# A change to a kernel

A Trainium2 kernel in raw Bass. Each change is traced through the code before it is run; then its result is given, and at the end why.

## The inputs

From the reference program:

~~~python
kernel_name = 'mk_vit_tower_d2_tok_img768_r4_0a89f5'
~~~

The reference program's inputs, by name, type and shape:

~~~text
x: float32 [8, 64, 112, 112]
L0_tok_W: float32 [192, 576]
L0_tok_b: float32 [192]
L0_attn_W_qkv: float32 [192, 576]
L0_attn_W_proj: float32 [192, 192]
L0_attn_b_proj: float32 [192]
L0_attn_temp: float32 [8, 1, 1]
L0_ffn_fc1_w: float32 [768, 192]
L0_ffn_fc1_b: float32 [768]
L0_ffn_fc2_w: float32 [192, 768]
L0_ffn_fc2_b: float32 [192]
L0_ffn_gate_pair: float32 [6, 2, 192]
L0_ffn_atom_in_w: float32 [5, 768, 192]
L0_ffn_atom_in_b: float32 [5, 768]
L0_ffn_atom_out_w: float32 [5, 192, 768]
L0_ffn_atom_out_b: float32 [5, 192]
L0_ffn_balance_bias: float32 [6, 2]
L1_attn_Wq: float32 [192, 192]
L1_attn_Wk: float32 [192, 192]
L1_attn_Wv: float32 [192, 192]
L1_attn_Wu: float32 [192, 192]
L1_attn_Wg: float32 [36, 192]
L1_attn_Wo: float32 [192, 192]
L1_attn_prior_mu: float32 [1, 1, 12, 16]
L1_attn_prior_log_tau: float32 [1, 1, 12, 1]
L1_ffn_ln_w: float32 [192]
L1_ffn_w_router: float32 [192, 16]
L1_ffn_wi: float32 [16, 192, 768]
L1_ffn_wo: float32 [16, 768, 192]
~~~

## The kernel

This version passes the check below. Parts that the changes do not touch are left out, as marked.

~~~python
from contextlib import ExitStack
import numpy as np
import concourse.bass as bass
from concourse import mybir
ALU = mybir.AluOpType
ACT = mybir.ActivationFunctionType
AX = mybir.AxisListType
F32 = mybir.dt.float32
U32 = mybir.dt.uint32
B, CIN, IMG = 8, 64, 112
D = 192
DH = D // 2
# ... lines 13 to 16 left out
NQ = NC // 4
# ... lines 18 to 30 left out
TPASS = 4
# ... lines 32 to 78 left out
def build_tower(nc, xin, packed, out, rows, wi, wo_e, nb=B):
    where, total = pack_columns()
    ctx = ExitStack()
    with ctx:
# ... lines 83 to 87 left out
        PS = ctx.enter_context(nc.psum_tensor("PS", [128, 8, 512], F32))
# ... lines 89 to 227 left out
        S = {n: sem(n) for n in (
# ... lines 229 to 233 left out
            "ot_done ot_out wo_done h3_ready rt_xh rt_turned rt_xt lg_done lg_out pick_ready slots_done xs_ready xo_ready res_ready out_written "
# ... lines 235 to 278 left out
        def pipelined(eng, lead_in, body, lead_out):
            lead_in()
            with eng.Fori(0, NQ - 1) as i:
                body(i)
            lead_out(NQ - 1)
        def hold(eng):
            eng.sem_inc(S["held"], 1)
# ... lines 286 to 363 left out
        def _(pe):
# ... lines 365 to 368 left out
            def turn(q, p, first=0):
                pe.wait_ge(S["xt_ready"], 2 * q + p + 1)
                pe.wait_ge(S["xh_ready"], 2 * q + p + 1)
                for j in range(2):
                    for k in range(2):
                        t = tr(PS[0:DH, first + p, (2 * k + j) * T:(2 * k + j + 1) * T],
                               xh[:, 2 * p + j, k * DH:(k + 1) * DH], ident[0:T, 0:T])
                t.then_inc(S["turned"], 1)
# ... lines 377 to 384 left out
            def fill(b, i):
                g = b * NQ + i
                pe.wait_ge(S["slots_kept"], g + 1)
                for c in range(4):
                    pe.wait_ge(S["pick_ready"], 4 * g + c + 1)
                    mm(PS[:, 6, 2 * D:2 * D + E], pick[:, c, :],
                       one(onehot[:, :, bass.ds(4 * i + c, 1)].rearrange("p e c -> p c e")),
                       start=c == 0, stop=c == 3, skip_group_check=True).then_inc(S["slots_done"], 1)
# ... lines 393 to 416 left out
            def conv_stage():
# ... lines 418 to 426 left out
                pipelined(pe, lambda: conv_quad(0), conv_next, lambda i: gram_of(0, i))
# ... lines 428 to 485 left out
                flat = onehot[:, :, :].rearrange("p e c -> p (e c)")
                mm(bank(4, T, E * NC), tri, flat, start=True, stop=True)
                pR.mark(mm(bank(5, T, E * NC), ones[0:T, 0:T], flat, start=True, stop=True), "sums")
            def front(b, after=None):
                if after is None:
                    chain_mirror(b)
                    chain_products(b)
                    chain_logits(b)
                    chain_projected(b)
                    chain_mixing(b)
                def stage_c(i, more):
                    q = b * (TPASS * NQ) + i
                    g = b * NQ + i
                    for p in range(2):
                        pe.wait_ge(S["xt_ready"], 2 * q + p + 3)
                        pe.wait_ge(S["h1_ready"], 2 * g + p + 1)
                        tile_pair(p, 6 + p, xT, mix, D).then_inc(S["mix_done"], 1)
                        if more:
                            turn(q + 1, p)
                for p in range(2):
                    turn(b * (TPASS * NQ), p)
                pe.wait_ge(dB.sem, dB.value(b, "mix"))
                hold(pe)
                for i in range(NQ):
                    stage_c(i, i < NQ - 1)
                def class_turned():
                    pe.wait_ge(dE.sem, dE.value(b, "xc"))
                    pe.wait_ge(S["gelu_done"], FT * (NQ * b + 1) + 4)
                    hold(pe)
                    for k in range(2):
                        m = tr(PS[0:DH, 5, k * NCLS:(k + 1) * NCLS], xc[:, k * DH:(k + 1) * DH],
                               ident[0:NCLS, 0:NCLS])
                    pE.mark(m, "turned")
                def class_hidden():
                    pe.wait_ge(aE.sem, aE.value(b, "xcT"))
                    pe.wait_ge(S["atoms_in"], 16)
                    for half in range(2):
                        for k in range(2):
                            for j in range(4):
                                at, n = (8 * j + 4 * half) * 128, 512 if j + half < 4 else 256
                                m = mm(PS[CP * j:CP * j + CP, 4 + half, 0:n], xcT[:, k, :],
                                       halves["atom_in"][:, k, at:at + n], start=k == 0, stop=k == 1)
                    pE.mark(m, "hidden")
                def class_back():
                    pe.wait_ge(aE.sem, aE.value(b, "hidT"))
                    for t in range(8):
                        p = 128 if t < 6 else 96
                        m = tr(PS[:, 4 + t // 4, (t % 4) * 128:(t % 4) * 128 + p],
                               chT[0:p, t // 4, (t % 4) * 128:(t % 4 + 1) * 128], ident[0:p, 0:p])
                    pE.mark(m, "back")
                def class_flags():
                    pe.wait_ge(dE.sem, dE.value(b, "diag1"))
                    pe.wait_ge(S["gelu_done"], FT * (NQ * b + 2) + 3)
                    pE.mark(mm(bank(4, 128, 2 * NCLS), ones[0:NCLS, :], cdiag[:, :, :].rearrange("p a n -> p (a n)"),
                               start=True, stop=True), "flags")
                def class_out(half):
                    if half == 0:
                        pe.wait_ge(dE.sem, dE.value(b, "sel"))
                    pe.wait_ge(S["gelu_done"], FT * (NQ * b + 3 + 2 * half) + 4)
                    pe.wait_ge(S["piece_in"], 16 * (2 * b + half) + 16)
                    hold(pe)
                    first, end = half * PIECE, (half + 1) * PIECE
                    for t in range(first, end):
                        j = t % 4
                        m = mm(PS[CP * j:CP * j + NCLS, 5, 0:D], csel[:, t // FT, t % FT, :], atom_out[:, t - first, :],
                               start=t < first + 4, stop=t >= end - 4)
                    pE.mark(m, "out" if half else "out0")
                def fc1_of(i, freed=lambda: None):
                    q = b * (TPASS * NQ) + NQ + i
                    g = b * NQ + i
                    pe.wait_ge(S["xt_ready"], 2 * q + 4)
                    for f in range(FT):
                        if f == 2:
                            freed()
                        if f >= 4:
                            pe.wait_ge(S["gelu_done"], FT * g + f - 3)
                        for k in range(2):
                            m = mm(PS[:, 2 + f % 4, 0:4 * T], halves["fc1"][:, k, f * 128:(f + 1) * 128],
                                   xT[:, k, :, :].rearrange("p c t -> p (c t)"), start=k == 0, stop=k == 1)
                        m.then_inc(S["fc1_done"], 1)
# ... lines 566 to 578 stand in the diff
                                       start=k == 0, stop=k == FT - 1)
                        m.then_inc(S["patches_done"], 1)
                def ordered():
                    if after is not None:
                        pe.wait_ge(dR.sem, dR.value(after, "prio"))
                        hold(pe)
                def hidden_read():
                    pe.wait_ge(dE.sem, dE.value(b, "pre"))
                    hold(pe)
                def flags_read():
                    pe.wait_ge(dE.sem, dE.value(b, "flags"))
                    hold(pe)
                def first_half_read():
                    pe.wait_ge(dE.sem, dE.value(b, "out3"))
                    hold(pe)
                def second_half_read():
                    pe.wait_ge(dE.sem, dE.value(b, "res"))
                    hold(pe)
                    if after is not None:
                        pe.wait_ge(S["h2_ready"], 2 * (b * NQ + NQ - 1) + 1)
                        fill(after, NQ - 2)
                def filled(i):
                    if after is not None:
                        fill(after, i)
                def results_added():
                    if after is not None:
                        pe.wait_ge(S["h1_ready"], 2 * NQ * b + 2 * NQ + 2)
                        hold(pe)
                        last_turned(after)
                turn_next(-1)
                fc1_of(0, results_added)
                if after is not None:
                    pe.wait_ge(S["gelu_done"], FT * NQ * b + 3)
                    hold(pe)
                    last_logits(after)
                turn_next(0)
                fc2_of(0)
                if after is not None:
                    route_sums(after)
                fc1_of(1, ordered)
                turn_next(1)
                class_turned()
                class_hidden()
                filled(0)
                fc2_of(1)
                class_back()
                fc1_of(2, hidden_read)
                turn_next(2)
                class_flags()
                filled(1)
                fc2_of(2)
                fc1_of(3, flags_read)
                turn_next(3)
                class_out(0)
                filled(2)
                fc2_of(3)
                fc1_of(4, first_half_read)
                turn_next(4)
                filled(3)
                fc2_of(4)
                fc1_of(5)
                turn_next(5)
                class_out(1)
                filled(4)
# ... lines 643 to 649 stand in the diff
                    for p in range(2):
                        pe.wait_ge(S["xt_ready"], 2 * q + p + 3)
                        pe.wait_ge(S["ug_out"], 2 * g + p + 1)
                        tile_pair(p, 2 + p, xT, halves["wug"], GU).then_inc(S["ug_done"], 1)
                        if more:
                            turn(q + 1, p)
                    pe.wait_ge(S["uprod_done"], g + 1)
                    for c in range(4):
                        pe.wait_ge(S["ug_out"], 2 * g + c // 2 + 3)
                        mm(bank(4 + c, T, D), tri, ug[:, c, 0:D], start=True, stop=False)
# ... lines 660 to 666 stand in the diff
                    conv_first(b + 1)
                pe.wait_ge(dG.sem, dG.value(b, "max"))
                pG.mark(tr(bank(2, HL, T), smax[:, :], ident[0:T, 0:T]), "maxT")
                pe.wait_ge(dG.sem, dG.value(b, "diag"))
                pG.mark(mm(bank(3, T, HL), ones[0:HL, 0:T], sdiag[:, :], start=True, stop=True), "max")
                pe.wait_ge(aG.sem, aG.value(b, "exp"))
                for k in range(2):
                    part = es[:, k * HL:(k + 1) * HL, :].rearrange("p h c -> p (h c)")
                    mm(bank(4 + k, T, HL * NC), tri, part, start=True, stop=True)
                    m = mm(bank(6 + k, T, HL * NC), ones[0:T, 0:T], part, start=True, stop=True)
                pG.mark(m, "sums")
                pe.wait_ge(aG.sem, aG.value(b, "state0"))
                pe.wait_ge(dG.sem, dG.value(b, "ga"))
                zero_sums()
                def head(i, c):
                    q = b * (TPASS * NQ) + 3 * NQ + i
                    g = b * NQ + i
                    pe.wait_ge(S["xt_ready"], 2 * q + c // 2 + 3)
                    if c == 0:
                        pe.wait_ge(S["xt_ready"], 2 * q + 4)
                    if c == 2:
                        pe.wait_ge(S["o_out"], 4 * g + 1)
                    for k in range(2):
                        m = mm(bank(2 + c, T, 2 * D), xT[:, k, c, :], halves["wqkv"][:, k, 0:2 * D],
                               start=k == 0, stop=k == 1)
                    m.then_inc(S["qk_done"], 1)
                    for k in range(2):
                        m = mm(PS[0:T, (6, 0)[c // 2], (c % 2) * D:(c % 2 + 1) * D], xT[:, k, c, :],
                               halves["wqkv"][:, k, 2 * D:3 * D], start=k == 0, stop=k == 1)
                    if c % 2 == 1:
                        m.then_inc(S["v_done"], 1)
                def turn_part(c, n, bk):
                    for k in range(3):
                        t = tr(PS[:, bk, k * T:(k + 1) * T],
                               qk[:, c, n * HL + 4 * k:n * HL + 4 * k + 4, :].rearrange("p h d -> p (h d)"),
                               ident[0:T, 0:T])
                    return t
                def turn_routed(n, p):
                    router_turn(b, n, p, 6, xh)
                def logits(n, x=xT):
                    router_logits(b, n, 6, x)
                def turn_keys(i, c):
                    g = b * NQ + i
                    pe.wait_ge(S["qk_ready"], 4 * g + c + 5)
                    if c == 0:
                        pe.wait_ge(S["v_out"], 2 * g + 1)
                    elif c == 1:
                        pe.wait_ge(S["kt_out"], 4 * g + 1)
                    else:
                        pe.wait_ge(S["qt_out"], 4 * g + c)
                    turn_part(c, 1, 6).then_inc(S["kt_done"], 1)
                def turn_queries(i, c, routed=False):
                    g = b * NQ + i
                    if c and routed:
                        pe.wait_ge(S["rt_xt"], 2 * (g - 2) + c - 1)
                        hold(pe)
                    elif c:
                        pe.wait_ge(S["kt_out"], 4 * g + c + 1)
                    turn_part(c, 0, 6 if c else 1).then_inc(S["qt_done"], 1)
                def turn_outputs(i, p, last=False):
                    g = b * NQ + i
                    pe.wait_ge(S["oln_ready"], 2 * g + p + 1)
                    if p:
                        pe.wait_ge(S["ot_out"], 2 * g + 1)
                    else:
                        pe.wait_ge(*((S["o_out"], 4 * g + 5) if last else (S["qt_out"], 4 * g + 5)))
                    for j in range(2):
                        for k in range(2):
                            m = tr(PS[0:DH, 1, (2 * k + j) * T:(2 * k + j + 1) * T],
                                   osum[:, 2 * p + j, k * DH:(k + 1) * DH], ident[0:T, 0:T])
                    m.then_inc(S["ot_done"], 1)
                def project_outputs(i, p, last=False):
                    g = b * NQ + i
                    pe.wait_ge(S["ot_out"], 2 * g + p + 1)
                    if not last and p == 0:
                        pe.wait_ge(S["v_out"], 2 * g + 4)
                    tile_pair(p, p, oT, halves["wo"], D).then_inc(S["wo_done"], 1)
                def scores(i, c):
                    g = b * NQ + i
                    pe.wait_ge(S["kt_out"], 4 * g + c + 1)
# ... lines 747 to 801 left out
                def turn_pair(i, p):
                    q = b * (TPASS * NQ) + 3 * NQ + i
                    if p:
                        pe.wait_ge(S["xt_ready"], 2 * q + 3)
                    turn(q, p, first=6 - p)
# ... lines 807 to 926 left out
        def _(act):
# ... lines 928 to 990 left out
            def front(b, after=None):
                if after is None:
                    chain_norm(b)
                    chain_exp(b)
                def first_normal(i, p):
                    q = b * (TPASS * NQ) + i
# ... lines 997 to 1003 left out
                if after is not None:
# ... lines 1005 to 1009 left out
                def mixed(i):
                    for p in range(2):
                        pair_out(b * (TPASS * NQ) + i, p, p)
                        first_normal(i + 1, p)
                for i in range(NQ - 1):
                    mixed(i)
                    if after is not None and i == 0:
                        router_deviation(after, NQ - 1)
                    if after is not None and i == 3:
                        last_root(after)
                xt_out(b * (TPASS * NQ) + NQ - 1)
# ... lines 1021 to 1024 left out
                xt_out(b * (TPASS * NQ) + NQ)
                act.wait_ge(dC.sem, dC.value(b * NQ + NQ - 1, "keep"))
                deviations(1, aR2, slice(4, NC), "sd")
                def gelus(i, amid=lambda: None):
                    g = b * NQ + i
                    act.wait_ge(S["patches_done"], 2 * g + 2)
                    for f in range(FT):
                        if f == 2:
                            amid()
# ... lines 1034 to 1036 left out
                def turned_next(i):
                    xt_out(b * (TPASS * NQ) + NQ + i + 1)
                    left(i)
                def left(i):
                    if after is not None:
                        residual(after, i)
                gelus(0, (lambda: last_turned(after)) if after is not None else (lambda: None))
                if after is not None:
                    router_kept(after, NQ - 1, 4)
                turned_next(0)
                if after is not None:
# ... lines 1048 to 1052 left out
                if after is not None:
# ... lines 1054 to 1076 left out
                xt_out(b * (TPASS * NQ) + 2 * NQ)
                act.wait_ge(dD.sem, dD.value(b * NQ + NQ - 1, "keep"))
                deviations(2, aR3, slice(NC - 4, NC), "sd")
                def ug_to_sbuf(i, more):
# ... lines 1081 to 1088 left out
                    if more:
                        xt_out(b * (TPASS * NQ) + 2 * NQ + i + 1)
                pipelined(act, lambda: hold(act),
# ... lines 1092 to 1099 left out
            def back(b, more):
# ... lines 1101 to 1108 left out
                def normal(i, behind=None):
                    q = b * (TPASS * NQ) + 3 * NQ + i
                    if behind is not None:
                        act.wait_ge(S["rt_turned"], 2 * (b * NQ + behind) + 2)
                        act.wait_ge(S["x_kept"], b * NQ + behind + 2)
# ... lines 1114 to 1160 left out
                def stage_h(i, first=False, last=False, routed=False):
# ... lines 1162 to 1197 left out
                    if routed and not last:
                        normal(i + 1, behind=i - 2)
# ... lines 1200 to 1202 left out
                    if not last:
                        pair_out(b * (TPASS * NQ) + 3 * NQ + i + 1, 0, 6)
# ... lines 1205 to 1214 left out
                    if not last:
                        pair_out(b * (TPASS * NQ) + 3 * NQ + i + 1, 1, 6)
                act.wait_ge(dR3.sem, dR3.value(b, "nbias"))
                normal(0)
                for p in range(2):
                    pair_out(b * (TPASS * NQ) + 3 * NQ, p, 6)
# ... lines 1221 to 1268 left out
        def _(dve):
# ... lines 1270 to 1273 left out
            def two_ahead(prepare, body, first=0, last=lambda: None):
                for i in range(first, 2):
                    prepare(i)
                with dve.Fori(0, NQ - 2) as i:
                    body(i, lambda: prepare(i + 2))
                body(NQ - 2, lambda: None)
                body(NQ - 1, last)
# ... lines 1281 to 1316 left out
            def normalise(q, i, n, x=hx):
                for p in range(2):
                    dve.wait_ge(S["turned"], 2 * q + p + 1)
                    for c in (2 * p, 2 * p + 1):
                        m = ts(xh[:, c, :], one(ch(x, i, c)), one(ch(mv[n], i, c)[:, :, 0:1]), ch(rs[n], i, c),
                               ALU.subtract, ALU.mult)
                    m.then_inc(S["xh_ready"], 1)
# ... lines 1324 to 1339 left out
            def picks(b, i):
                for c in range(4):
                    dve.wait_ge(S["slots_done"], 4 * (b * NQ + i) + c + 1)
                    ts(pick[:, c, :], w("iota128"), ch(posx, i, c),
                       w("tokid")[:, bass.ds(b * NC + 4 * i + c, 1)], ALU.is_equal, ALU.mult)\
                        .then_inc(S["pick_ready"], 1)
# ... lines 1346 to 1355 left out
            def slots_sum(b):
                pair = slots[:, bass.ds(b // 2, 1), :].rearrange("p a e -> p (a e)")
                tt(pair, pair, PS[:, 6, 2 * D:2 * D + E], ALU.add).then_inc(S["slots_kept"], 1)
# ... lines 1359 to 1456 left out
                dR.mark(tt(rtmp[:, :, :], lg[:, :, :], spread(rmax[:, :], 1, E), ALU.subtract), "shift")
                dR.mark(tt(prio[:, :, :], lg[:, :, :], spread(rmax[:, :], 1, E), ALU.is_equal), "eq")
                settle(dR, b, "eq")
                dR.mark(stt(prio[:, :, :], prio[:, :, :], -1000.0, spread(w("iota128")[:, 0:E], 2, NC), ALU.mult, ALU.add),
                        "first")
                settle(dR, b, "first")
                dR.mark(red(posx[:, :], prio[:, :, :].rearrange("p e c -> p c e"), AX.X, ALU.min), "lowest")
                settle(dR, b, "lowest")
                dR.mark(tt(onehot[:, :, :], prio[:, :, :], spread(posx[:, :], 1, E), ALU.is_equal), "onehot")
            def route_prob(b):
                dve.wait_ge(aR.sem, aR.value(b, "exp"))
                dR.mark(red(prob[:, :], rtmp[:, :, :].rearrange("p e c -> p c e"), AX.X, ALU.add), "psum")
                settle(dR, b, "psum")
                dR.mark(nc.vector.reciprocal(prob[:, :], prob[:, :]), "prob")
                settle(dR, b, "prob")
                dR.mark(tt(prs[:, :], prob[:, :], rn[:, :], ALU.mult), "prs")
                dR.mark(cp(h[:, :, PROB], prob[:, :]), "keepp")
            def route_order(b):
                dve.wait_ge(pR.sem, pR.value(b, "sums"))
                flat = [t[:, :, :].rearrange("p e c -> p (e c)") for t in (prio, rtmp, onehot)]
                dR.mark(nc.vector.tensor_tensor_scan(flat[0], w("reset")[:, 0:E * NC], bank(5, T, E * NC), 0.0,
                                                     ALU.mult, ALU.add), "scan")
                settle(dR, b, "scan")
                dR.mark(tt(flat[0], flat[0], bank(5, T, E * NC), ALU.subtract), "excl")
                settle(dR, b, "excl")
                dR.mark(tt(flat[0], flat[0], bank(4, T, E * NC), ALU.add), "prio")
            def route_places(b):
                flat = [t[:, :, :].rearrange("p e c -> p (e c)") for t in (prio, rtmp, onehot)]
                settle(dR, b, "prio")
                dR.mark(ts(flat[1], flat[0], CAP + 0.5, None, ALU.is_lt), "under")
                settle(dR, b, "under")
                dR.mark(tt(flat[2], flat[2], flat[1], ALU.mult), "keep")
                settle(dR, b, "keep")
                dR.mark(tt(flat[1], flat[0], flat[2], ALU.mult), "pz")
                settle(dR, b, "pz")
                dR.mark(red(posx[:, :], rtmp[:, :, :].rearrange("p e c -> p c e"), AX.X, ALU.add), "pos")
                settle(dR, b, "pos")
                dR.mark(ts(posx[:, :], posx[:, :], w("poff")[:, bass.ds(b, 1)], None, ALU.add), "posx")
                settle(dR, b, "posx")
            def front(b, after=None):
                if after is None:
                    chain_gram(b)
                    chain_mirrored(b)
                    chain_products(b)
                    chain_logits(b)
                    chain_softmax(b)
                    chain_projected(b)
                    chain_mixing(b)
                def mixed(i, prepare_next):
                    g = b * NQ + i
                    for p in range(2):
                        dve.wait_ge(S["bias_in"], 2 * NQ * b + i + 1)
                        dve.wait_ge(S["mix_done"], 2 * g + p + 3)
                        add_pair(i, p, 6 + p, x=hc, to=hc).then_inc(S["h1_ready"], 1)
                    prepare_next()
                    dve.wait_ge(S["h1_ready"], 2 * g + 4)
                    stats(dC, g, i, 1, x=hc)
                h_class = hc[0:NCLS, 0, :]
                def next_quad(i):
                    normalise(b * (TPASS * NQ) + NQ + i + 1, i + 1, 1, x=hc)
                def first_normal():
                    dve.wait_ge(aR2.sem, aR2.value(b, "sd0"))
                    dR2.mark(nc.vector.reciprocal(rs[1][:, 0:4], rs[1][:, 0:4]), "rstd0")
                    settle(dR2, b, "rstd0")
                    dE.mark(cp(cres[:, :], h_class), "h")
                    dE.mark(ts(xc[:, :], h_class, mv[1][0:NCLS, 0, 0:1], rs[1][0:NCLS, 0:1], ALU.subtract, ALU.mult),
                            "xc")
                    next_quad(-1)
                for i in range(NQ):
                    mixed(i, first_normal if i == NQ - 2 else lambda: None)
                    if after is not None and i == 1:
                        router_scale(after, NQ - 1)
                        last_square(after)
                    if after is not None and i == 2:
                        last_routed(after)
                    if after is not None and i == 4:
                        last_rms(after)
                dve.wait_ge(aR2.sem, aR2.value(b, "sd"))
                dR2.mark(nc.vector.reciprocal(rs[1][:, 4:NC], rs[1][:, 4:NC]), "rstd")
                settle(dR2, b, "rstd")
# ... lines 1537 to 1543 stand in the diff
                            dve.wait_ge(S["rows_written"], 16 * (after * NQ + i) + 32)
                        amid()
                        for p in range(2):
                            dve.wait_ge(S["bias_in"], 2 * NQ * b + NQ + i + 1)
                            dve.wait_ge(S["patches_done"], 2 * g + p + 3)
                            add_pair(i, p, 6 + p, x=hc).then_inc(S["h2_ready"], 1)
                            if p == 0 and after is not None and 0 < i < NQ - 1:
# ... lines 1551 to 1556 stand in the diff
                    dE.mark(tt(cprod[:, 2, :], xc[:, :], xc[:, :], ALU.mult), "sq")
                    settle(dE, b, "sq")
                    dE.mark(red(csum[:, :], cprod[:, :, :], AX.X, ALU.add), "sum")
                    next_quad(0)
                    if after is not None:
                        route_choice(after)
                        route_prob(after)
                        settle(dR, after, "keepp")
                        hold(dve)
                        dve.wait_ge(S["x_kept"], NQ * after + NQ + 1)
                        hold(dve)
                        route_order(after)
                    next_quad(1)
                    if after is not None:
                        route_places(after)
                    fed(0)
                    if after is not None:
                        picks(after, 0)
                    fed(1)
                    dve.wait_ge(pE.sem, pE.value(b, "back"))
                    back = PS[:, 4:6, :].rearrange("p s c -> p (s c)").rearrange("p (t j n) -> p j t n", t=8, j=4)
                    tt(cpre[:, 0:24, :].rearrange("p (j t) n -> p j t n", j=3), back[:, 0:3, :, 0:NCLS],
                       spread(w("in_b")[:, 0:24].rearrange("p (j t) -> p j t", j=3), 3, NCLS), ALU.add)
                    dE.mark(tt(cpre[:, 24:30, :], back[:, 3, 0:6, 0:NCLS],
                               spread(w("in_b")[:, 24:30], 2, NCLS), ALU.add), "pre")
                    next_quad(2)
                    dve.wait_ge(aE.sem, aE.value(b, "norm"))
                    dE.mark(ts(csum[:, 2:3], csum[:, 2:3], 1e-12, None, ALU.max), "nmax")
                    settle(dE, b, "nmax")
                    dE.mark(nc.vector.reciprocal(csum[:, 2:3], csum[:, 2:3]), "nrec")
                    settle(dE, b, "nrec")
                    dE.mark(stt(clog[:, :], csum[:, 0:2], csum[:, 2:3], w("bal"), ALU.mult, ALU.add), "log")
                    settle(dE, b, "log")
                    dE.mark(tt(cext[:, 0:1], clog[:, 0:1], clog[:, 1:2], ALU.max), "max")
                    dE.mark(tt(cext[:, 1:2], clog[:, 0:1], clog[:, 1:2], ALU.min), "min")
                    settle(dE, b, "min")
                    dE.mark(tt(cext[:, 1:2], cext[:, 1:2], cext[:, 0:1], ALU.subtract), "diff")
                    dE.mark(tt(cflag[:, 0:1], clog[:, 0:1], clog[:, 1:2], ALU.is_ge), "flag0")
                    dE.mark(tt(cflag[:, 1:2], clog[:, 0:1], clog[:, 1:2], ALU.is_lt), "flag1")
                    dve.wait_ge(aE.sem, aE.value(b, "exp"))
                    dE.mark(ts(cext[:, 0:1], cext[:, 1:2], 1.0, None, ALU.add), "p1")
                    settle(dE, b, "p1")
                    dE.mark(nc.vector.reciprocal(cext[:, 0:1], cext[:, 0:1]), "p")
                    for n in range(2):
                        dE.mark(ts(cdiag[:, n, :], ident[0:NCLS, 0:NCLS], cflag[:, n:n + 1], None, ALU.mult), f"diag{n}")
                    dve.wait_ge(pE.sem, pE.value(b, "flags"))
                    dE.mark(cp(cflagb[:, :], bank(4, 128, 2 * NCLS)), "flags")
                    fed(2)
                    next_quad(3)
                    dve.wait_ge(aE.sem, aE.value(b, "gelu"))
                    settle(dE, b, "flags")
                    for a in range(3):
                        for t in range(2):
                            n = 2 * a + t
                            ts(csel[:, 3 + t, :, n], chid[:, a, :, n], cflagb[:, n:n + 1], None, ALU.mult)
                            m = ts(csel[:, a, :, n], chid[:, 3 + t, :, n], cflagb[:, NCLS + n:NCLS + n + 1], None, ALU.mult)
                    dE.mark(m, "sel")
                    out_b = w("out_b").rearrange("p (r n) -> p r n", r=2)
                    dE.mark(ts(cbias[:, :], out_b[:, 0, :], cflag[:, 0:1], None, ALU.mult), "bias0")
                    settle(dE, b, "bias0")
                    dE.mark(stt(cbias[:, :], out_b[:, 1, :], cflag[:, 1:2], cbias[:, :], ALU.mult, ALU.add), "bias")
                    settle(dE, b, "bias")
                    def outs(half):
                        dve.wait_ge(pE.sem, pE.value(b, "out" if half else "out0"))
                        for j in range(4):
                            name = f"out{4 * half + j}"
                            dE.mark(tt(cbias[:, :], cbias[:, :], PS[CP * j:CP * j + NCLS, 5, 0:D], ALU.add), name)
                            settle(dE, b, name)
                    outs(0)
                    fed(3)
                    next_quad(4)
                    fed(4)
                    next_quad(5)
                    outs(1)
                    dE.mark(stt(cres[:, :], cbias[:, :], cext[:, 0:1], cres[:, :], ALU.mult, ALU.add), "res")
                    fed(5)
                    if after is not None:
                        dve.wait_ge(S["slots_done"], 4 * (NQ * after + NQ - 2) + 8)
                        slots_sum(after)
                        picks(after, NQ - 1)
                    dve.wait_ge(dE.sem, dE.value(b, "res"))
                    dR3.mark(cp(h[0:NCLS, 0, 0:D], cres[:, :]), "class")
                    settle(dR3, b, "class")
                    dR3.mark(nc.vector.bn_stats(bns[:, 0, :], h[:, 0, 0:D]), "stat")
                    settle(dR3, b, "stat")
                    hold(dve)
                    dR3.mark(nc.vector.bn_aggr(mv[2][:, 0, :], bns[:, 0, :]), "agg")
                    settle(dR3, b, "agg")
                    def second_normal():
                        dve.wait_ge(aR3.sem, aR3.value(b, "sd0"))
# ... lines 1647 to 1656 stand in the diff
                    dR3.mark(stt(nbias[:, :], mv[2][:, :, 0], -1.0, rs[2][:, :], ALU.mult, ALU.mult), "nbias")
                    if after is not None:
                        dve.wait_ge(S["out_written"], 16 * NQ * b + 16)
                    hold(dve)
                if after is None:
                    patches(b, None)
                else:
                    hold(dve)
                    with dve.Fori(after, after + 1) as now:
                        patches(now + 1, now)
                def s_of(i, prepare_next):
                    g = b * NQ + i
                    prepare_next()
                    dve.wait_ge(S["us_done"], 4 * g + 8)
                    tt(uprod[:, :, :], ug[:, :, 0:D], PS[0:T, 4:8, 0:D], ALU.mult).then_inc(S["uprod_done"], 1)
                    dve.wait_ge(S["uprod_done"], g + 2)
                    red(sraw[:, :, :], uprod[:, :, :].rearrange("p c (h d) -> p c h d", h=HL), AX.X, ALU.add)\
                        .then_inc(S["s_kept"], 1)
# ... lines 1675 to 1681 stand in the diff
                dve.wait_ge(pG.sem, pG.value(b, "maxT"))
                dG.mark(red(smaxT[:, :], bank(2, HL, T), AX.X, ALU.max), "maxT")
                settle(dG, b, "maxT")
                dG.mark(ts(sdiag[:, :], ident[0:HL, 0:HL], smaxT[:, :], None, ALU.mult), "diag")
                dve.wait_ge(pG.sem, pG.value(b, "max"))
                dG.mark(tt(es[:, 0:HL, :], es[:, HL:2 * HL, :], spread(bank(3, T, HL), 2, NC), ALU.subtract), "shift")
                if more:
                    for p in range(2):
                        dve.wait_ge(S["conv_done"], 2 * NQ * (b + 1) + p + 3)
                        tt(hc[:, 2 * p:2 * p + 2, :], bank(p, T, 2 * D).rearrange("p (c n) -> p c n", c=2),
                           spread(w("tok_b"), 1, 2), ALU.add).then_inc(S["conv_out"], 1)
                dve.wait_ge(pG.sem, pG.value(b, "sums"))
                cumf = cum[:, :, :].rearrange("p (k h) c -> p k (h c)", k=2)
                for k in range(2):
                    dG.mark(nc.vector.tensor_tensor_scan(cumf[:, k, :], w("reset")[:, 0:HL * NC], bank(6 + k, T, HL * NC),
                                                         0.0, ALU.mult, ALU.add), f"scan{k}")
                settle(dG, b, "scan1")
                dG.mark(tt(cumf, cumf, PS[0:T, 6:8, 0:HL * NC], ALU.subtract), "excl")
                settle(dG, b, "excl")
                dG.mark(tt(cumf, cumf, PS[0:T, 4:6, 0:HL * NC], ALU.add), "sum")
                settle(dG, b, "sum")
                dve.wait_ge(aG.sem, aG.value(b, "gates"))
                gt = gates[:, :, :].rearrange("p c h -> p h c")
                sig1, sigh = gt[:, 0:HL, :], gt[:, HL:2 * HL, :]
                dG.mark(ts(cum[:, 0:HL, :], cum[:, 0:HL, :], 1e-12, None, ALU.add), "eps")
                settle(dG, b, "eps")
                dG.mark(nc.vector.reciprocal(cum[:, 0:HL, :], cum[:, 0:HL, :]), "einv")
                settle(dG, b, "einv")
                dG.mark(tt(coef[:, 0, :, :], cum[:, 0:HL, :], sigh, ALU.mult), "al")
                dG.mark(tt(coef[:, 1, :, :], sig1, sigh, ALU.subtract), "be0")
                settle(dG, b, "be0")
                dG.mark(tt(coef[:, 1, :, :], coef[:, 1, :, :], spread(invt[:, :], 1, HL), ALU.mult), "be")
                settle(dG, b, "be")
                dG.mark(tt(coef[:, 2, :, :], coef[:, 1, :, :], cum[:, HL:2 * HL, :], ALU.mult), "ga0")
                settle(dG, b, "ga0")
                dG.mark(tt(coef[:, 2, :, :], coef[:, 2, :, :], sigh, ALU.add), "ga1")
                settle(dG, b, "ga1")
                dG.mark(stt(coef[:, 2, :, :], coef[:, 2, :, :], -1.0, spread(invt[:, :], 1, HL), ALU.mult, ALU.mult),
                        "ga")
                def rope(i, c):
                    g = b * NQ + i
                    dve.wait_ge(S["qk_done"], 4 * g + c + 1)
                    dve.wait_ge(S["qk_ready"], 4 * g + c + 1)
                    x = bank(2 + c, T, 2 * D).rearrange("p (h d e) -> p h d e", d=HD // 2, e=2)
                    r1, r2 = (r[:, c, :, :].rearrange("p h (d e) -> p h d e", e=2) for r in (rope1, rope2))
                    tt(r1, x, spread(spread(one(ch(cos, i, c)), 1, 2 * HL), 3, 2), ALU.mult)
                    lo, hi = slice(0, HD // 4), slice(HD // 4, HD // 2)
                    for to, frm in ((lo, hi), (hi, lo)):
                        m = tt(r2[:, :, to], x[:, :, frm],
                               spread(spread(one(ch(sin, i, c)[:, :, to]), 1, 2 * HL), 3, 2), ALU.mult)
                    m.then_inc(S["rope_done"], 1)
                def squares_summed(i, p):
                    pair = slice(2 * p, 2 * p + 2)
                    dve.wait_ge(S["squared"], 4 * (b * NQ + i) + 2 * p + 2)
                    dH.mark(red(nrm[:, pair, :], rope1[:, pair, :, :], AX.X, ALU.add), f"ss{p}")
                def norms(i, p):
                    g = b * NQ + i
                    pair = slice(2 * p, 2 * p + 2)
                    dve.wait_ge(S["rn_ready"], 2 * g + p + 1)
                    dN.mark(ts(nrm[:, pair, :], nrm[:, pair, :], 1e-12, None, ALU.max), f"nmax{p}")
                    settle(dN, g, f"nmax{p}")
                    dN.mark(nc.vector.reciprocal(nrm[:, pair, :], nrm[:, pair, :]), f"nrec{p}")
                def masked(i, c):
                    g = b * NQ + i
                    if c >= 2:
                        dve.wait_ge(S["o_done"], 4 * g + c - 1)
                    for j in range(4):
                        dve.wait_ge(S["s_done"], 16 * g + 4 * c + j + 1)
                        tt(att[:, c % 2, :, j, :], bank(2 + j, T, 3 * T).rearrange("p (k t) -> p k t", k=3),
                           spread(tri, 1, 3), ALU.mult).then_inc(S["s_out"], 1)
                def weigh(i, c, last):
                    g = b * NQ + i
                    dve.wait_ge(S["o_done"], 4 * g + c + 1)
                    if c == 0:
                        dve.wait_ge(S["c_ready"], g + 1)
                    for n, heads_of in enumerate((slice(0, 8), slice(8, HL))):
                        k = heads_of.stop - heads_of.start
                        m = tt(o3[:, c, heads_of, :, :],
                               bank(n, T, k * 3 * HD).rearrange("p (h j d) -> p h j d", h=k, j=3),
                               spread(cq[:, c, heads_of, :], 3, HD), ALU.mult)
# ... lines 1762 to 1791 left out
                def stage_h(i, first=False, last=False, behind=False):
                    if behind:
                        dve.wait_ge(S["turned"], 2 * (b * (TPASS * NQ) + 3 * NQ + i) + 4)
# ... lines 1795 to 1802 left out
                    if behind:
# ... lines 1804 to 1817 left out
                    if behind:
# ... lines 1819 to 1844 left out
                with dve.Fori(2, NQ - 1) as i:
                    stage_h(i, behind=True)
                stage_h(NQ - 1, last=True, behind=True)
# ... lines 1848 to 1878 left out
            with dve.Fori(0, NQ) as i:
                picks(nb - 1, i)
                unrouted(nb - 1, i)
                dve.wait_ge(S["slots_done"], 4 * (NQ * (nb - 1) + i) + 8)
                slots_sum(nb - 1)
# ... lines 1884 to 1927 left out
        def _(pool):
            tt, ts, cp = nc.gpsimd.tensor_tensor, nc.gpsimd.tensor_scalar, nc.gpsimd.tensor_copy
            pool.wait_ge(S["packed_in"], 16)
            give_leads(pool, gates_kept=1, v3_ready=4, qk_ready=4, slots_done=4)
# ... lines 1932 to 1939 left out
            def image(b, after=None):
                with pool.Fori(0, NQ) as i:
                    add_bias(b, i, 2 * (b * (TPASS * NQ) + i) + 2, "bproj", hc)
                if after is not None:
# ... lines 1944 to 1947 left out
                with pool.Fori(0, NQ) as i:
                    if after is not None:
                        scaled(after, i)
                    add_bias(b, i, 2 * (b * (TPASS * NQ) + NQ + i) + 2, "fc2_b", hc)
# ... lines 1952 to 2099 left out
    both = np.transpose(taps[0:2], (0, 2, 1, 3)).reshape(128, 3, D)
# ... lines 2101 to 2173 left out
~~~

## The check

Each version is built for the chip and then run in the instruction-level simulator with its race detector on. The run must end, and the outputs must be finite and agree with the reference within bounds. A version can fail by a data race, a semaphore race, a deadlock, NaN or inf, wrong values, a read of memory that it has not written, or a refusal by the build. The simulator fills memory that was never written with NaN and refuses most reads of bytes that still belong to an earlier tile.

## Change 1, to the kernel above

~~~diff
--- before.py
+++ after.py
@@ -566,13 +566,15 @@
                 def turn_next(i):
                     for p in range(2):
                         turn(b * (TPASS * NQ) + NQ + i + 1, p)
-                def fc2_of(i):
+                def fc2_of(i, amid=lambda: None):
                     g = b * NQ + i
                     pe.wait_ge(S["gelu_done"], FT * g + FT)
                     for p in range(2):
                         pe.wait_ge(S["h2_ready"], 2 * g + p + 1)
                         if p == 0:
                             pe.wait_ge(S["h1_ready"], 2 * NQ * b + 2 * NQ + 2)
+                        else:
+                            amid()
                         for j in range(2):
                             for k in range(FT):
                                 m = mm(PS[0:T, 6 + p, j * D:(j + 1) * D], hid[:, k, 2 * p + j, :], fc2[:, k, :],
@@ -643,7 +645,7 @@
                 fc2_of(5)
                 fc1_of(NQ - 1, second_half_read)
                 filled(NQ - 1)
-                fc2_of(NQ - 1)
+                fc2_of(NQ - 1, lambda: [turn(b * (TPASS * NQ) + 2 * NQ, p) for p in range(2)])
                 def stage_f(i, more):
                     q = b * (TPASS * NQ) + 2 * NQ + i
                     g = b * NQ + i
@@ -660,7 +662,7 @@
                         pe.wait_ge(S["before_kept"], b + 4 * g + c + 1)
                         mm(bank(4 + c, T, D), ones[0:T, 0:T], usum[:, c, :], start=False, stop=True)\
                             .then_inc(S["us_done"], 1)
-                pipelined(pe, lambda: [turn(b * (TPASS * NQ) + 2 * NQ, p) for p in range(2)],
+                pipelined(pe, lambda: hold(pe),
                           lambda i: stage_f(i, True), lambda i: stage_f(i, False))
             def back(b, more):
                 if more:
@@ -1537,7 +1539,7 @@
                 def patches(b, after):
                     def next_quad(i):
                         normalise(b * (TPASS * NQ) + NQ + i + 1, i + 1, 1, x=hc)
-                    def fed(i, amid=lambda: None):
+                    def fed(i, amid=lambda: None, behind=lambda: None):
                         g = b * NQ + i
                         if after is not None:
                             unrouted(after, i)
@@ -1551,6 +1553,7 @@
                                 slots_sum(after)
                                 picks(after, i)
                         dve.wait_ge(S["h2_ready"], 2 * g + 4)
+                        behind()
                         stats(dD, g, i, 2)
                     settle(dE, b, "xc")
                     dE.mark(tt(cprod[:, 0:2, :], gate, spread(xc[:, :], 1, 2), ALU.mult), "prod")
@@ -1647,10 +1650,10 @@
                         dR3.mark(nc.vector.reciprocal(rs[2][:, 0:NC - 4], rs[2][:, 0:NC - 4]), "rstd0")
                         settle(dR3, b, "rstd0")
                         normalise(b * (TPASS * NQ) + 2 * NQ, 0, 2)
-                    fed(NQ - 1, second_normal)
-                    if after is not None:
-                        dve.wait_ge(S["slots_done"], 4 * (NQ * after + NQ - 1) + 8)
-                        slots_sum(after)
+                        if after is not None:
+                            dve.wait_ge(S["slots_done"], 4 * (NQ * after + NQ - 1) + 8)
+                            slots_sum(after)
+                    fed(NQ - 1, second_normal, lambda: normalise(b * (TPASS * NQ) + 2 * NQ + 1, 1, 2))
                     dve.wait_ge(aR3.sem, aR3.value(b, "sd"))
                     dR3.mark(nc.vector.reciprocal(rs[2][:, NC - 4:NC], rs[2][:, NC - 4:NC]), "rstd")
                     settle(dR3, b, "rstd")
@@ -1675,7 +1678,7 @@
                     dve.wait_ge(S["s_kept"], 2 * g + 1)
                     tt(es[:, HL:2 * HL, bass.ds(4 * i, 4)].rearrange("p h c -> p c h"), sraw[:, :, :],
                        ch(scoef, i, 0, 4), ALU.mult).then_inc(S["s_kept"], 1)
-                two_ahead(lambda i: normalise(b * (TPASS * NQ) + 2 * NQ + i, i, 2), s_of, first=1)
+                two_ahead(lambda i: normalise(b * (TPASS * NQ) + 2 * NQ + i, i, 2), s_of, first=2)
             def back(b, more):
                 dve.wait_ge(S["s_kept"], 2 * NQ * b + 2 * NQ)
                 dG.mark(red(smax[:, :], es[:, HL:2 * HL, :], AX.X, ALU.max), "max")
~~~

### Trace

1. Hunks in order.
- `fc2_of` gains `amid`, called at p == 1 before the bank 7 matmuls.
- The last `fc2_of(NQ - 1, ...)` passes `turn(b*TPASS*NQ + 2*NQ, p)` for p = 0, 1: PSUM banks 0 and 1, `xh`, `xt_ready`, `xh_ready`, `turned`.
- PE `pipelined` has a `hold(pe)` lead-in in place of those turns.
- `fed` gains `behind`, called after the h2 wait and before `stats`.
- `slots_sum(after)` and its `slots_done` wait move from behind `fed(NQ - 1)` into `second_normal`; this reads bank 6, columns 384 to 384+E, and increments `slots_kept`. `behind` does `normalise(2*NQ + 1, 1, 2)`.
- `two_ahead(..., first=2)` skips the preparation of quad 1.

2. Counts for the moved turns. NQ is 7, since `fc2_of(5)` precedes `fc2_of(NQ - 1)`. With b = 0, q = 14. `turn(14, 0)` waits `xt_ready` >= 29 and `xh_ready` >= 29; `turn(14, 1)` waits for 30 on both. The numbers are the same as before; only the place differs. `xh` quad 14 is written by `normalise(.. + 2*NQ, 0, 2)` in `second_normal`. Can PE wait for ever? In `fed(NQ - 1)` the DVE calls `amid()` ahead of `dve.wait_ge(S["patches_done"], 2 * g + p + 3)`, so the xh increments need no fc2 result of this quad. `xt_ready` needs the evacuation of quad 13, issued by ACT in `turned_next(5)`. No cycle shows there.

3. Does the early turn let ACT overwrite `xT` too soon? `xt_out` of quad 14 follows `turned`, whose increments come from PE instructions behind all of `fc1_of(6)`. Matmuls complete in program order on PE, so the reads of `xT` by fc1 are over. fc2 reads `hid`, not `xT`. Banks 0 and 1 are guarded by the `xt_ready` waits inside `turn`. What the omitted `unrouted` body touches is not visible.

4. `behind`: `normalise(15, 1, 2)` waits `turned` >= 31 and 32. If the count has a lead of 2, which the form 2q+p+1 requires, turn(14, 0) makes 31 and turn(14, 1) makes 32. PE issues both before fc2's p = 1 matmuls, and DVE reaches `behind` only after `h2_ready` >= 2g+4, which needs those matmuls. The wait can therefore be met. The scale `rs[2][:, 4:8]` lies inside `rs[2][:, 0:NC - 4]`, made and settled as "rstd0". `h` for quad 1 was finished in `fed(1)`. The class row is in chunk 0 only. All are written before the read.

5. `two_ahead` with first=2: `range(2, 2)` is empty, quad 0 was prepared in `second_normal`, quad 1 in `behind`, and the loop trips i = 0..4 prepare 2..6. Each quad is normalised once, so `xh_ready` receives two increments per quad. PE `stage_f(0, True)` still turns quad 15. The removed lead-in contained only the two turns, and they are executed once elsewhere.

6. The moved `slots_sum`. Its wait is `slots_done` >= 4*(7*after + 6) + 8. With the lead of 4 from `give_leads(..., slots_done=4)`, the fourth matmul of `fill(after, 6)` gives exactly that. PE issues `filled(NQ - 1)` ahead of `fc2_of(NQ - 1)`, and its picks were made by `picks(after, NQ - 1)` before `fed(6)`. The value read is complete, and no deadlock comes from it.

7. What else is in bank 6? `fill` writes `PS[:, 6, 2 * D:2 * D + E]`; `slots_sum` reads those columns. `fc2_of` writes `PS[0:T, 6 + p, j * D:(j + 1) * D]`, which at p = 0 is bank 6, columns 0 to 383. The bytes are disjoint but bank and quadrants are the same. The Trainium skill's PSUM page states that a TensorE write and a VectorE read in one bank and quadrant collide even at disjoint columns, and that the guard must be by bank.

8. Is the pair ordered now? In the old text DVE passed `patches_done` for p = 0 and 1 before reading bank 6, so fc2's writes had landed; the next PE write to bank 6 (us sums, c = 2) waits `uprod_done`. In the new text `slots_sum` runs in `amid()`, before the `patches_done` wait. fc2 before read: not enforced. Read before fc2: PE's waits between fill(6) and the p = 0 matmuls are `gelu_done` >= 7g-style FT*g+FT, `h2_ready` >= 2g+1 and `h1_ready` >= 2*NQ*b + 2*NQ + 2. The second, with its lead of 2, means the p = 0 add of quad 5; the third belongs to the mixing phase. Neither follows `slots_sum`. The new `amid()` with its `xh_ready` wait stands only at p == 1, after the bank 6 matmuls, and those xh increments also precede `slots_sum` in DVE order.

9. Might ACT close it through `gelu_done`? The printed `gelus` waits `patches_done` >= 2g+2, a previous-quad condition. The call for the last quad is in omitted lines; it would have to wait on `slots_kept` or a later DVE mark to close this. Nothing printed does so.

10. How are the sister cases guarded? For 0 < i < NQ-1 `slots_sum` stands after the p = 0 `add_pair`, hence after fc2's bank 6 part, with bank 7 still in progress. The sum of fill(5) is followed by fill(6), whose `pe.wait_ge(S["slots_kept"], g + 1)` holds PE until that read is done. Before fill(5), PE waits `h2_ready` >= 2*(b*NQ + 6) + 1, whose only visible use is to keep its write off bank 6 while DVE reads other columns. The sum of fill(6) has no following fill before fc2, so the edge is missing for it alone.

11. Timing: the fill completes while the final gelus may still be running, but nothing makes the read finish before fc2 starts. The order is luck of schedule, not an edge. The new path runs whenever `after` is not None.

12. Weighing: data flow, counts and loops are consistent. The one fault is bank 6: VectorE reads it in `slots_sum(after)` while TensorE may write it in `fc2_of(NQ - 1)` at p = 0. The forecast is a race report on this PSUM bank. The remaining chance of passing lies in a check that looks only at bytes or at actual overlap, or in an unseen ACT wait.

Verdict before the run: it fails with a data race (chance of passing: 23 in 100).

### Result

The version failed with a data race.

~~~text
PsumBankConflict: PSUM bank conflict (core 0): DVE READ(PS) and the earlier PE WRITE(PS) both use PSUM bank 6, partitions 0-31, and nothing orders them: the earlier instruction is PE instruction #4242 and engine DVE is only synchronized with PE instructions through #4230.
Prior Instruction I-4781 :  PE Matmult out=[dt.float32@PS_set+3264:[[4096, 112], [1, 192]]] in=[dt.float32@W_set+5480:[[18624, 128], [1, 192]], dt.float32@U_set+2352:[[10624, 128], [1, 112]]] start_tensor_calc=False stop_tensor_calc=True tile_size=(128, 128) tile_position=(0, 0)  update:S[patches_done]++1
Current Instruction I-13188 : DVE TensorTensor wait:S[slots_done]>=R[DVE_tmp_13185] out=[dt.float32@slots_set:R[DVE_tmp_12427][[64, 128], [1, 16]]] in=[dt.float32@slots_set:R[DVE_tmp_12427][[64, 128], [1, 16]], dt.float32@PS_set+3456:[[4096, 128], [1, 16]]] op=AluOpType.add  update:S[slots_kept]++1
~~~

## Why change 1 failed

Another version passed the same check. Against the failing version:

~~~diff
--- before.py
+++ after.py
@@ -1549,9 +1549,10 @@
                             dve.wait_ge(S["bias_in"], 2 * NQ * b + NQ + i + 1)
                             dve.wait_ge(S["patches_done"], 2 * g + p + 3)
                             add_pair(i, p, 6 + p, x=hc).then_inc(S["h2_ready"], 1)
-                            if p == 0 and after is not None and 0 < i < NQ - 1:
+                            if p == 0 and after is not None and i > 0:
                                 slots_sum(after)
-                                picks(after, i)
+                                if i < NQ - 1:
+                                    picks(after, i)
                         dve.wait_ge(S["h2_ready"], 2 * g + 4)
                         behind()
                         stats(dD, g, i, 2)
@@ -1650,9 +1651,6 @@
                         dR3.mark(nc.vector.reciprocal(rs[2][:, 0:NC - 4], rs[2][:, 0:NC - 4]), "rstd0")
                         settle(dR3, b, "rstd0")
                         normalise(b * (TPASS * NQ) + 2 * NQ, 0, 2)
-                        if after is not None:
-                            dve.wait_ge(S["slots_done"], 4 * (NQ * after + NQ - 1) + 8)
-                            slots_sum(after)
                     fed(NQ - 1, second_normal, lambda: normalise(b * (TPASS * NQ) + 2 * NQ + 1, 1, 2))
                     dve.wait_ge(aR3.sem, aR3.value(b, "sd"))
                     dR3.mark(nc.vector.reciprocal(rs[2][:, NC - 4:NC], rs[2][:, NC - 4:NC]), "rstd")
~~~

The moved call in `second_normal`, `slots_sum(after)`, reads `PS[:, 6, 2 * D:2 * D + E]`. It runs in `amid()`, before the wait on `patches_done`. Its only wait on that PE work is `slots_done`, which `fill(after, NQ - 1)` satisfies. PE then goes on to `fc2_of(NQ - 1)`, whose p = 0 matmuls write bank 6. Their waits on `gelu_done`, `h2_ready` and `h1_ready` do not, on the printed lines, follow the read.

The message names this pair: PS+3264 is 6·512 + 192 (j = 1) and PS+3456 is 6·512 + 384. The columns are disjoint but the bank is shared. PE #4242 lies 12 past #4230, likely the 2·FT matmuls with FT = 6, so #4230 is likely the last fill.

The rule comes from the message, and the Trainium skill's PSUM page agrees: guard by bank and quadrant, not by address.

Both repair hunks cure it. The sum now follows the p = 0 `add_pair`, behind `patches_done` >= 2g+3. The next bank 6 writes follow `turn(q + 1, p)`, which needs the `xh_ready` that `behind` gives later on DVE.

The original kernel summed after both `patches_done` waits. The result on a chip can be wrong too: an overlapping TensorE write and VectorE read raise `PSUM_COLLISION`, even at disjoint columns (this kernel not run on one).

The trace in hindsight. The forecast was right. Steps 7 and 8 decided it: same bank at disjoint columns, and no PE wait that follows `slots_sum`.

One false step: 8 says of the old text "the next PE write to bank 6 (us sums, c = 2) waits `uprod_done`" as the guard. DVE's own wait of g+2 after its increment shows a lead of 1, so g+1 on the first trip is already met by earlier work. What protected it was `turn(q + 1, p)`, waiting for the `xh_ready` of quad 1, normalised after the sum. Also in 8, "7g-style" is wrong beside FT*g+FT; FT is likely 6.

Step 9 left the omitted last `gelus` open; the message settles that nothing there orders the pair. Step 11's remark on timing is a guess.

To carry over. When a PSUM read is moved ahead of a wait, list every other engine's access to that bank and quadrant, reads and disjoint columns included, and check both that earlier accesses are awaited and that later ones wait for the read.
